# Count-block ring deepened from four to six slots, with two slots laid over an idle node buffer, squares scratch moved, and one square root reordered on the scalar engine

A Trainium2 kernel in raw Bass, reviewed for correctness before it was run.

## The reference

~~~python
import numpy as np
import jax
import jax.numpy as jnp
def _softmax(x, axis=-1):
    return jax.nn.softmax(x, axis=axis)
def _gelu(x):
    return jax.nn.gelu(x, approximate=True)
def _silu(x):
    return jax.nn.silu(x)
def _sigmoid(x):
    return jax.nn.sigmoid(x)
def _layernorm(x, axis=-1, eps=1e-05):
    m = jnp.mean(x, axis=axis, keepdims=True)
    v = jnp.var(x, axis=axis, keepdims=True)
    return (x - m) / jnp.sqrt(v + eps)
def _scatter_add(tgt, idx, src, axis=0):
    return tgt.at[idx].add(src)
def _segment_sum(src, seg, n):
    return jax.ops.segment_sum(src, seg, n)
kernel_name = 'mk_gnn_preln_d2_gnn_r8_59654a'
def setup_inputs(seed: int=0):
    np.random.seed(seed)
    _w = jnp.asarray
    def _rec_inputs():
        import jax
        import jax.numpy as jnp
        _gk = jax.random.key(seed)
        x = -0.0005121 + 1.001 * jax.random.normal(jax.random.fold_in(_gk, 1), (6250, 64), jnp.float32)
        src = jax.random.randint(jax.random.fold_in(_gk, 2), (200000,), 0, 6250, jnp.int32)
        dst = jax.random.randint(jax.random.fold_in(_gk, 3), (200000,), 0, 6250, jnp.int32)
        _o = jnp.argsort(dst, stable=True)
        src = src[_o]
        dst = dst[_o]
        edge_attr_8 = jax.random.uniform(jax.random.fold_in(_gk, 12), (200000, 8), jnp.float32, 0.0, 1)
        edge_attr_9 = 0.00031416 + 0.999952 * jax.random.normal(jax.random.fold_in(_gk, 13), (200000, 9), jnp.float32)
        return (x, src, dst, edge_attr_8, edge_attr_9)
    x, src, dst, edge_attr_8, edge_attr_9 = _rec_inputs()
    def _L0_gnn_setup():
        import jax, jax.numpy as jnp
        import numpy as np
        N = 6250
        E = 150000
        D_IN = 64
        D_H = 64
        L = 3
        TAU = 1.0
        EPS = 1e-30
        LN_EPS = 1e-05
        ALPHA = 0.5
        def scatter_logsumexp(src, index, n, tau=TAU, eps=EPS):
            scaled = src.astype(jnp.float32) / tau
            max_val = jax.ops.segment_max(scaled, index, num_segments=n)
            exp_val = jnp.exp(scaled - max_val[index])
            sum_exp = jax.ops.segment_sum(exp_val, index, num_segments=n)
            deg = jnp.bincount(index, length=n)
            has_nbr = (deg > 0)[:, None]
            max_safe = jnp.where(has_nbr, max_val, 0.0)
            out = tau * (max_safe + jnp.log(jnp.maximum(sum_exp, eps)))
            return jnp.where(has_nbr, out, 0.0).astype(src.dtype)
        def layer_norm(h, gamma, beta):
            mu = jnp.mean(h, axis=-1, keepdims=True)
            var = jnp.var(h, axis=-1, keepdims=True)
            return (h - mu) * jax.lax.rsqrt(var + LN_EPS) * gamma + beta
        key = jax.random.key(seed)
        ks = jax.random.split(key, 8)
        x = jax.random.normal(ks[0], (N, D_IN), dtype=jnp.float32)
        edge_src = jax.random.randint(ks[1], (E,), 0, N)
        edge_dst = jax.random.randint(ks[2], (E,), 0, N)
        s_in = 1.0 / np.sqrt(D_IN)
        s_l = 1.0 / np.sqrt(2 * D_H)
        W_in = jax.random.uniform(ks[3], (D_H, D_IN), minval=-s_in, maxval=s_in, dtype=jnp.float32)
        b_in = jax.random.uniform(ks[4], (D_H,), minval=-s_in, maxval=s_in, dtype=jnp.float32)
        W_l = jax.random.uniform(ks[5], (L, D_H, 2 * D_H), minval=-s_l, maxval=s_l, dtype=jnp.float32)
        b_l = jax.random.uniform(ks[6], (L, D_H), minval=-s_l, maxval=s_l, dtype=jnp.float32)
        gamma_l = jnp.ones((L, D_H), dtype=jnp.float32)
        beta_l = jnp.zeros((L, D_H), dtype=jnp.float32)
        return {'x': x, 'edge_src': edge_src, 'edge_dst': edge_dst, 'W_in': W_in, 'b_in': b_in, 'W_l': W_l, 'b_l': b_l, 'gamma_l': gamma_l, 'beta_l': beta_l}
    _L0_gnn_all = _L0_gnn_setup()
    _L0_gnn_in = {k: v for k, v in _L0_gnn_all.items() if k in ('W_in', 'b_in', 'W_l', 'b_l', 'gamma_l', 'beta_l')}
    del _L0_gnn_all
    def _L1_gnn_setup():
        import jax, jax.numpy as jnp
        import numpy as np
        N_NODES = 6250
        N_EDGES = 100000
        NODE_DIM = 64
        SH_DIM = 9
        RADIAL_DIM = 8
        HIDDEN_DIM = 128
        LN_EPS = 1e-05
        def _linear_init(key, fan_in, fan_out):
            kw, kb = jax.random.split(key)
            bound = 1.0 / np.sqrt(fan_in)
            W = jax.random.uniform(kw, (fan_in, fan_out), minval=-bound, maxval=bound, dtype=jnp.float32)
            b = jax.random.uniform(kb, (fan_out,), minval=-bound, maxval=bound, dtype=jnp.float32)
            return (W, b)
        def _layernorm(x, g, b):
            mu = jnp.mean(x, axis=-1, keepdims=True)
            var = jnp.var(x, axis=-1, keepdims=True)
            return (x - mu) * jax.lax.rsqrt(var + LN_EPS) * g + b
        key = jax.random.key(seed)
        ks = jax.random.split(key, 12)
        node_feats = jax.random.normal(ks[0], (N_NODES, NODE_DIM), dtype=jnp.float32)
        edge_index = jax.random.randint(ks[1], (2, N_EDGES), 0, N_NODES, dtype=jnp.int64)
        edge_sh = jax.random.normal(ks[2], (N_EDGES, SH_DIM), dtype=jnp.float32)
        edge_radial = jax.random.uniform(ks[3], (N_EDGES, RADIAL_DIM), dtype=jnp.float32)
        msg_in = NODE_DIM + SH_DIM + RADIAL_DIM
        W1, b1 = _linear_init(ks[4], msg_in, HIDDEN_DIM)
        W2, b2 = _linear_init(ks[5], HIDDEN_DIM, HIDDEN_DIM)
        W3, b3 = _linear_init(ks[6], HIDDEN_DIM, NODE_DIM)
        U1, ub1 = _linear_init(ks[7], 2 * NODE_DIM, HIDDEN_DIM)
        ln1_g = jnp.ones((HIDDEN_DIM,), jnp.float32)
        ln1_b = jnp.zeros((HIDDEN_DIM,), jnp.float32)
        U2, ub2 = _linear_init(ks[8], HIDDEN_DIM, NODE_DIM)
        ln2_g = jnp.ones((NODE_DIM,), jnp.float32)
        ln2_b = jnp.zeros((NODE_DIM,), jnp.float32)
        G, gb = _linear_init(ks[9], 2 * NODE_DIM, NODE_DIM)
        return dict(node_feats=node_feats, edge_index=edge_index, edge_sh=edge_sh, edge_radial=edge_radial, W1=W1, b1=b1, W2=W2, b2=b2, W3=W3, b3=b3, U1=U1, ub1=ub1, ln1_g=ln1_g, ln1_b=ln1_b, U2=U2, ub2=ub2, ln2_g=ln2_g, ln2_b=ln2_b, G=G, gb=gb)
    _L1_gnn_all = _L1_gnn_setup()
    _L1_gnn_in = {k: v for k, v in _L1_gnn_all.items() if k in ('W1', 'b1', 'W2', 'b2', 'W3', 'b3', 'U1', 'ub1', 'ln1_g', 'ln1_b', 'U2', 'ub2', 'ln2_g', 'ln2_b', 'G', 'gb')}
    del _L1_gnn_all
    return {'x': x, 'src': src, 'dst': dst, 'edge_attr_8': edge_attr_8, 'edge_attr_9': edge_attr_9, 'L0_gnn_W_in': _L0_gnn_in['W_in'], 'L0_gnn_b_in': _L0_gnn_in['b_in'], 'L0_gnn_W_l': _L0_gnn_in['W_l'], 'L0_gnn_b_l': _L0_gnn_in['b_l'], 'L0_gnn_gamma_l': _L0_gnn_in['gamma_l'], 'L0_gnn_beta_l': _L0_gnn_in['beta_l'], 'L1_gnn_W1': _L1_gnn_in['W1'], 'L1_gnn_b1': _L1_gnn_in['b1'], 'L1_gnn_W2': _L1_gnn_in['W2'], 'L1_gnn_b2': _L1_gnn_in['b2'], 'L1_gnn_W3': _L1_gnn_in['W3'], 'L1_gnn_b3': _L1_gnn_in['b3'], 'L1_gnn_U1': _L1_gnn_in['U1'], 'L1_gnn_ub1': _L1_gnn_in['ub1'], 'L1_gnn_ln1_g': _L1_gnn_in['ln1_g'], 'L1_gnn_ln1_b': _L1_gnn_in['ln1_b'], 'L1_gnn_U2': _L1_gnn_in['U2'], 'L1_gnn_ub2': _L1_gnn_in['ub2'], 'L1_gnn_ln2_g': _L1_gnn_in['ln2_g'], 'L1_gnn_ln2_b': _L1_gnn_in['ln2_b'], 'L1_gnn_G': _L1_gnn_in['G'], 'L1_gnn_gb': _L1_gnn_in['gb']}
def reference(x, src, dst, edge_attr_8, edge_attr_9, L0_gnn_W_in, L0_gnn_b_in, L0_gnn_W_l, L0_gnn_b_l, L0_gnn_gamma_l, L0_gnn_beta_l, L1_gnn_W1, L1_gnn_b1, L1_gnn_W2, L1_gnn_b2, L1_gnn_W3, L1_gnn_b3, L1_gnn_U1, L1_gnn_ub1, L1_gnn_ln1_g, L1_gnn_ln1_b, L1_gnn_U2, L1_gnn_ub2, L1_gnn_ln2_g, L1_gnn_ln2_b, L1_gnn_G, L1_gnn_gb):
    import jax
    import jax.numpy as jnp
    def _L0_gnn_ref(x, edge_src, edge_dst, W_in, b_in, W_l, b_l, gamma_l, beta_l):
        import jax, jax.numpy as jnp
        import numpy as np
        N = 6250
        E = 150000
        D_IN = 64
        D_H = 64
        L = 3
        TAU = 1.0
        EPS = 1e-30
        LN_EPS = 1e-05
        ALPHA = 0.5
        def scatter_logsumexp(src, index, n, tau=TAU, eps=EPS):
            scaled = src.astype(jnp.float32) / tau
            max_val = jax.ops.segment_max(scaled, index, num_segments=n)
            exp_val = jnp.exp(scaled - max_val[index])
            sum_exp = jax.ops.segment_sum(exp_val, index, num_segments=n)
            deg = jnp.bincount(index, length=n)
            has_nbr = (deg > 0)[:, None]
            max_safe = jnp.where(has_nbr, max_val, 0.0)
            out = tau * (max_safe + jnp.log(jnp.maximum(sum_exp, eps)))
            return jnp.where(has_nbr, out, 0.0).astype(src.dtype)
        def layer_norm(h, gamma, beta):
            mu = jnp.mean(h, axis=-1, keepdims=True)
            var = jnp.var(h, axis=-1, keepdims=True)
            return (h - mu) * jax.lax.rsqrt(var + LN_EPS) * gamma + beta
        h = x @ W_in.T + b_in
        for i in range(L):
            src_feat = h[edge_src]
            agg = scatter_logsumexp(src_feat, edge_dst, N)
            hc = jnp.concatenate([h, agg], axis=-1)
            h_new = hc @ W_l[i].T + b_l[i]
            h_new = jax.nn.relu(layer_norm(h_new, gamma_l[i], beta_l[i]))
            h = ALPHA * h + (1.0 - ALPHA) * h_new
        return h
    def _L1_gnn_ref(node_feats, edge_index, edge_sh, edge_radial, W1, b1, W2, b2, W3, b3, U1, ub1, ln1_g, ln1_b, U2, ub2, ln2_g, ln2_b, G, gb):
        import jax, jax.numpy as jnp
        import numpy as np
        N_NODES = 6250
        N_EDGES = 100000
        NODE_DIM = 64
        SH_DIM = 9
        RADIAL_DIM = 8
        HIDDEN_DIM = 128
        LN_EPS = 1e-05
        def _linear_init(key, fan_in, fan_out):
            kw, kb = jax.random.split(key)
            bound = 1.0 / np.sqrt(fan_in)
            W = jax.random.uniform(kw, (fan_in, fan_out), minval=-bound, maxval=bound, dtype=jnp.float32)
            b = jax.random.uniform(kb, (fan_out,), minval=-bound, maxval=bound, dtype=jnp.float32)
            return (W, b)
        def _layernorm(x, g, b):
            mu = jnp.mean(x, axis=-1, keepdims=True)
            var = jnp.var(x, axis=-1, keepdims=True)
            return (x - mu) * jax.lax.rsqrt(var + LN_EPS) * g + b
        src, dst = (edge_index[0], edge_index[1])
        msg_input = jnp.concatenate([node_feats[src], edge_sh, edge_radial], axis=-1)
        h = jax.nn.silu(msg_input @ W1 + b1)
        h = jax.nn.silu(h @ W2 + b2)
        messages = h @ W3 + b3
        aggregated = jax.ops.segment_sum(messages, dst, num_segments=node_feats.shape[0])
        update_input = jnp.concatenate([node_feats, aggregated], axis=-1)
        gate = jax.nn.sigmoid(update_input @ G + gb)
        u = jax.nn.silu(_layernorm(update_input @ U1 + ub1, ln1_g, ln1_b))
        update = _layernorm(u @ U2 + ub2, ln2_g, ln2_b)
        return node_feats + gate * update
    edge_index = jnp.stack([src, dst])
    h = jnp.maximum(_layernorm(x, axis=-1), 0.0)
    x = x + _L0_gnn_ref(h, src, dst, L0_gnn_W_in, L0_gnn_b_in, L0_gnn_W_l, L0_gnn_b_l, L0_gnn_gamma_l, L0_gnn_beta_l)
    h = jnp.maximum(_layernorm(x, axis=-1), 0.0)
    x = x + _L1_gnn_ref(h, edge_index, edge_attr_9, edge_attr_8, L1_gnn_W1, L1_gnn_b1, L1_gnn_W2, L1_gnn_b2, L1_gnn_W3, L1_gnn_b3, L1_gnn_U1, L1_gnn_ub1, L1_gnn_ln1_g, L1_gnn_ln1_b, L1_gnn_U2, L1_gnn_ub2, L1_gnn_ln2_g, L1_gnn_ln2_b, L1_gnn_G, L1_gnn_gb)
    return x
_drawn_inputs = setup_inputs
def setup_inputs(seed=0):
    import zlib
    import numpy as np
    out = dict(_drawn_inputs(seed))
    spreads = {'L0_gnn_gamma_l': (1.0, 0.2),
     'L0_gnn_beta_l': (0.0, 0.1),
     'L1_gnn_ln1_g': (1.0, 0.2),
     'L1_gnn_ln1_b': (0.0, 0.314),
     'L1_gnn_ln2_g': (1.0, 0.2),
     'L1_gnn_ln2_b': (0.0, 0.281)}
    factors = {'edge_attr_8': 8.0,
     'edge_attr_9': 4.286,
     'L0_gnn_b_in': 7.227,
     'L0_gnn_b_l': 4.424,
     'L1_gnn_b1': 2.959,
     'L1_gnn_ub1': 3.36,
     'L1_gnn_gb': 8.0}
    for name, (base, spread) in spreads.items():
        noise = np.random.default_rng([zlib.crc32(name.encode()), seed]).standard_normal(out[name].shape)
        drawn = base * np.exp(spread * noise) if base else spread * noise
        out[name] = jnp.asarray(drawn.astype(out[name].dtype))
    for name, factor in factors.items():
        out[name] = (out[name] * factor).astype(out[name].dtype)
    return out
~~~

## The kernel before

This version passed the check below.

Parts that the change does not touch are left out, as marked.

~~~python
from contextlib import ExitStack
import concourse.bass as bass
from concourse import mybir
F32 = mybir.dt.float32
BF16 = mybir.dt.bfloat16
FP16 = mybir.dt.float16
I32 = mybir.dt.int32
U32 = mybir.dt.uint32
ALU = mybir.AluOpType
ACT = mybir.ActivationFunctionType
AX = mybir.AxisListType
P = 128
N_NODES, D, HID = 6250, 64, 128
N_EDGES, N_ATTR, LAYERS = 200000, 17, 3
J = -(-N_NODES // P)
NPAD = P * J
GT = 7
NG = J // GT
TB = 4
BE = TB * P
SLOTS = 4
BODY = SLOTS * BE
NB = -(-N_EDGES // BODY)
EPAD = NB * BODY
ET = EPAD // P
WD = 8
NW = NPAD // WD
WB = P // WD
WT = 3
WE = WT * P
GE = 32
EROWS = EPAD // GE - P // GE + 1
WG = 7
WQ = NW // WG
WCOLS = WD * J
WSLOTS = 4
QUAD = WSLOTS * WT
DVE_HOTS = QUAD - 1
QUADS = WB // WSLOTS
RING = 4
BODIES = J // RING
PARTS = 3
HALVES = (0, (J + 1) // 2), ((J + 1) // 2, J)
MAX_WINDOW = WE - GE + 1
MAX_RANGE = 40.0
NORM_MAX = 8.0
LN_EPS = 1e-5
SUM_EPS = 1e-30
LEAST_SUM = 1e-18
BIG = 1e30
DMA = 16
W_COLS, _at = {}, 0
for _name, _rows, _cols in [("w_l", 2 * D, LAYERS * D), ("w_in", D, D), ("W1x", D, HID), ("W1e", N_ATTR, HID),
                            ("W2", HID, HID), ("W3", HID, D), ("U1", 2 * D, HID), ("U2", HID, D), ("G", 2 * D, D),
                            ("b2", HID, 1), ("ln1_g", HID, 1), ("ln1_b", HID, 1)]:
    W_COLS[_name] = (_at, _rows, _cols)
    _at += _cols
W_TOTAL = _at
# ... lines 59 to 64 left out
V_TOTAL = _at
def build(nc, x_in, dst_in, prev_in, first_in, src_in, srcl_in, attr_in, w_in, v_in, out):
    with ExitStack() as ctx:
        def sb(name, shape, dt=F32):
            return ctx.enter_context(nc.sbuf_tensor(name, shape, dt))
        def sem(name):
            return ctx.enter_context(nc.semaphore(name))
        h_tab = nc.dram_tensor("h_tab", (NPAD, D), F32).ap()
        p_tab = nc.dram_tensor("p_tab", (NPAD, HID), F32).ap()
        scan_rows = nc.dram_tensor("scan_rows", (EPAD, P), F32).ap()
        drop_d = nc.dram_tensor("drop_d", (1, EPAD + BODY), F32).ap()
        keep_d = nc.dram_tensor("keep_d", (1, EPAD + BODY), F32).ap()
        edge_d = nc.dram_tensor("edge_d", (EPAD // GE, GE), I32).ap()
        edge_w = nc.dram_tensor("edge_w", (EROWS, P), I32).ap()
        count_d = nc.dram_tensor("count_d", (J, P, J * P), FP16).ap()
# ... lines 80 to 89 left out
        ybuf = sb("ybuf", [P, J, D])
        wide = sb("wide", [P, J, P])
        ends = sb("ends", [P, J, P])
        mean, var, rstd, end_tile, end_f, start_f, has, degree = (sb(n, [P, J]) for n in (
            "mean", "var", "rstd", "end_tile", "end_f", "start_f", "has", "degree"))
# ... lines 95 to 103 left out
        node_no, after_node, sign_sum = (sb(n, [P, J]) for n in ("node_no", "after_node", "sign_sum"))
        iota_w, iota_s = sb("iota_w", [P, WCOLS], FP16), sb("iota_s", [P, P, QUAD], BF16)
        extreme = sb("extreme", [P, 2 * D])
        diag = sb("diag", [P, 2 * D])
# ... lines 108 to 111 left out
        arena = sb("arena", [P, 20400])
        def carve(at, n, parts=P):
            return arena[0:parts, at:at + n]
        rows = carve(0, BODY).rearrange("p (k t f) -> p k t f", k=SLOTS, t=TB)
        outrow = carve(2048, BODY).rearrange("p (k t f) -> p k t f", k=SLOTS, t=TB)
        segmask = carve(4096, BODY).rearrange("p (k e) -> p k e", k=SLOTS)
        scan = carve(6144, BODY + 1)
        top = carve(8208, BODY + 1, D)
        bufA = carve(10272, BODY).rearrange("p (k e) -> p k e", k=SLOTS)
        bufB = carve(12320, BODY).rearrange("p (k e) -> p k e", k=SLOTS)
        attrT = carve(14368, BODY, N_ATTR).rearrange("p (k e) -> p k e", k=SLOTS)
        dst_l, prev_l, src_l = (carve(at, ET).bitcast(I32) for at in (10272, 12320, 14368))
        drop_l, keep_l, starts, pack = carve(0, ET), carve(2048, ET), carve(4096, ET), carve(6144, ET).bitcast(I32)
        firsts = carve(8208, ET).bitcast(I32)
        NE = WG * WE
        win_edges = carve(16416, NE, WQ).bitcast(I32)
        iota_i = carve(16416 + NE, WCOLS).bitcast(I32)
        win_rows, win_end_rows = (carve(at, WG * P, WQ).bitcast(I32).rearrange("p (c e) -> p c e", c=WG)
                                  for at in (16416, 16416 + NE + WCOLS))
        win_upto = carve(0, WG * P, WQ).rearrange("p (c e) -> p c e", c=WG)
        key_a, key_b = carve(0, NE, WQ), carve(NE, NE, WQ)
        BLK = J * P
        blocks = carve(0, RING * BLK // 2).bitcast(FP16).rearrange("p (r a d) -> p r a d", r=RING, a=J)
        at = RING * BLK // 2
        keyT_a = carve(at, WT * NW).rearrange("p (i w) -> p i w", i=WT)
        keyT_b = carve(at + WT * NW, WT * (NW + WSLOTS) // 2).bitcast(BF16).rearrange("p (w i) -> p w i", i=WT)
        hot_a = carve(at + 2 * WT * NW, WSLOTS * WT * WCOLS // 2).bitcast(BF16)\
            .rearrange("p (s i c) -> p s i c", s=WSLOTS, i=WT)
        hot_b = carve(at + 2 * WT * NW + WSLOTS * WT * WCOLS // 2, QUAD * P // 2).bitcast(BF16)\
            .rearrange("p (c n) -> p c n", n=QUAD), \
            carve(at + WT * NW + WT * (NW + WSLOTS) // 2, QUAD * P // 2).bitcast(BF16).rearrange("p (c n) -> p c n", n=QUAD)
        squares = stage[:, :, :, :].rearrange("p s t f -> p (s t f)")[:, 0:WCOLS // 2].bitcast(BF16)
        first_parts = carve(2 * BLK // 2, J * PARTS * D // 2).bitcast(BF16).rearrange("p (a c) -> p a c", a=J)
        parts = carve(at, J * PARTS * D // 2).bitcast(BF16).rearrange("p (a c) -> p a c", a=J)
        ps = ctx.enter_context(nc.psum_tensor("ps", [P, 8, 512], F32))
        xT = [ps[:, k, :] for k in range(SLOTS)]
        back = [ps[:, SLOTS + k, :] for k in range(SLOTS)]
        def W(name):
            a, r, c = W_COLS[name]
            return weights[0:r, a:a + c]
        def V(name, a=0, n=None):
            s, c = V_COLS[name]
            return rowvec[:, s + a:s + a + (c if n is None else n)]
        dst_tiles = dst_in.rearrange("o (t e) -> (o t) e", e=P)
        loaded = sem("loaded")
# ... lines 157 to 160 left out
        tile_known, tile_fetched = sem("tile_known"), sem("tile_fetched")
        end_known, start_summed, ends_known = (sem(n) for n in ("end_known", "start_summed", "ends_known"))
        pack_ready, pack_stored = sem("pack_ready"), sem("pack_stored")
        rows_stored = sem("rows_stored")
# ... lines 165 to 176 left out
        src_hot_ready, act_hot_ready, square_ready = (sem(n) for n in ("src_hot_ready", "act_hot_ready", "square_ready"))
        block_stored = [sem(f"block_stored{r}") for r in range(2)]
        block_loaded = [sem(f"block_loaded{r}") for r in range(RING)]
        exp_in, exp_done, rest_ready, part_done, parts_ready, block_used, sums_read = (sem(n) for n in (
            "exp_in", "exp_done", "rest_ready", "part_done", "parts_ready", "block_used", "sums_read"))
# ... lines 182 to 217 left out
        G_IN, G_LAYER = 0, NG
        G_TABLE, G_SUM, G_UPDATE, G_OUT = (NG * (1 + LAYERS + n) for n in range(4))
# ... lines 220 to 222 left out
        NORM_IN, NORM_L, NORM_P, NORM_U, NORM_O = 1, 2, 2 + LAYERS, 3 + LAYERS, 4 + LAYERS
# ... lines 224 to 226 left out
        LOADS = 5
        @block.sync
        def _(sp):
# ... lines 230 to 265 left out
                store_h()
                with sp.Fori(0, LAYERS) as l:
                    with sp.Fori(0, NB) as i:
                        c = l * NB + i
                        for k in range(SLOTS):
                            sp.wait_ge(e0.fall_done, SLOTS * c + k + 1)
                            sp.dma_start(segmask[0:D, k, :],
                                         drop_d[:, bass.ds((i + 1) * BODY + k * BE, BE)].partition_broadcast(D))\
                              .then_inc(e0.mask_loaded[k], DMA)
                        store_rows(e0, c, i)
                    sp.wait_ge(h_ready, l + 2)
                    store_h()
                for k in range(SLOTS):
                    sp.wait_ge(e0.mask_loaded[k], DMA * (LAYERS * NB + 1))
            def by_counts():
                def store_block(j, r, n):
                    sp.wait_ge(block_part, (WB // 2) * (j + 1))
                    sp.dma_start(count_d[bass.ds(j, 1), :, :].rearrange("o p c -> (o p) c"),
                                 blocks[:, r, :, :].rearrange("p a d -> p (a d)")).then_inc(block_stored[r], DMA)
                    sp.wait_ge(block_stored[r], DMA * n)
                    sp.sem_inc(block_free, 1)
                with sp.Fori(0, J // 2) as i:
                    for r in range(2):
                        store_block(2 * i + r, r, i + 1)
                store_block(J - 1, 0, J // 2 + 1)
                def load_block(l, j, r):
                    sp.wait_ge(block_used, l * J + j + 1)
                    sp.dma_start(blocks[:, r, :, :].rearrange("p a d -> p (a d)"),
                                 count_d[bass.ds(j, 1), :, :].rearrange("o p c -> (o p) c"))\
                      .then_inc(block_loaded[r], DMA)
                with sp.Fori(0, LAYERS - 1) as m:
                    l = m + 1
                    sp.wait_ge(block_used, l * J + RING)
                    sp.sem_inc(alone["sp"], 1)
                    with sp.Fori(0, BODIES) as i:
                        for r in range(RING):
                            load_block(l, RING * i + r, r)
                    load_block(l, J - 1, 0)
            sp.wait_ge(way_known, 1)
            counts = sp.to_reg(sp.value_load(use_counts[0:1, 0:1], min_val=0, max_val=1))
            with sp.If_ne(counts, 0):
                by_counts()
            with sp.Else():
                by_edges()
            sp.wait_ge(x_ready, 1)
            for k in range(SLOTS):
                sp.dma_start(segmask[:, k, :], keep_d[:, k * BE:(k + 1) * BE].partition_broadcast(P))\
                  .then_inc(e1.mask_loaded[k], DMA)
                sp.dma_start(attrT[:, k, :], attr_in[:, k * BE:(k + 1) * BE]).then_inc(attr_loaded[k], DMA)
            with sp.Fori(0, NG) as g:
                sp.wait_ge(node_used, G_TABLE + g + 3)
                sp.dma_start(p_tab.rearrange("(j p) d -> p j d", p=P)[:, bass.ds(g * GT, GT), :], wide[:, bass.ds(g * GT, GT), :])\
                  .then_inc(p_stored, DMA)
            with sp.Fori(0, NB) as i:
# ... lines 320 to 336 left out
        def _(pool):
# ... lines 338 to 403 left out
            pool.wait_ge(ends_known, 1)
            pool.wait_ge(p_stored, NG * DMA)
            with pool.Fori(0, NB) as i:
                for k in range(SLOTS):
# ... lines 408 to 423 left out
        def _(pe):
            def turn(n, s, width):
# ... lines 426 to 428 left out
                for t in range(GT):
                    last = pe.transpose(ps[0:width, 2 * s + t // TB, (t % TB) * P:(t % TB + 1) * P],
                                        stage[:, s, t, 0:width], ident[:, :])
                last.then_inc(node_turned, 1)
            def multiply(n, s, width, products, slots):
                pe.wait_ge(node_copied, n + 3)
                pe.wait_ge(node_used, n + 3 - slots)
                bank = 4 + 2 * s if slots == 2 else 4
                for w, cols in products:
# ... lines 438 to 441 left out
                    bank += 2
                last.then_inc(node_product, 1)
            def node_phase(n0, width, products, slots=2):
                turn(n0, 0, width)
# ... lines 446 to 457 left out
            def node_starts():
                pe.wait_ge(end_known, 1)
                pe.matmul(ps[:, 2, 0:J], shift[:, :], end_f[:, :], start=True, stop=False, skip_group_check=True)
                pe.matmul(ps[:, 2, 1:J], wrap[:, :], end_f[:, 0:J - 1], start=False, stop=True, skip_group_check=True)\
                  .then_inc(start_summed, 1)
            node_phase(G_IN, D, [(W("w_in"), D)])
            pe.wait_ge(ext_ready, 1)
            pe.transpose(ps[:, 0, 0:P], extreme[:, :], ident[:, :]).then_inc(ext_turned, 1)
            pe.wait_ge(diag_ready, 2)
            pe.matmul(ps[:, 1, 0:P], ones[:, :], diag[:, :], start=True, stop=True).then_inc(ext_spread, 1)
            pe.matmul(ps[:, 2, 0:1], ones[:, :], peak[:, 3:4], start=True, stop=True).then_inc(ext_spread, 1)
            def layer_product(l):
                node_phase(l * NG + G_LAYER, 2 * D, [(weights[:, bass.ds(l * D + W_COLS["w_l"][0], D)], D)])
            def by_edges():
                node_starts()
                pe.wait_ge(starts_read, 1)
                with pe.Fori(0, LAYERS) as l:
                    with pe.Fori(0, NB) as i:
                        c = l * NB + i
                        b = c * SLOTS
                        for k in range(SLOTS):
                            pe.wait_ge(e0.gathered[k], TB * DMA * (c + 1))
                            pe.wait_ge(e0.term_done, b + k + 1)
                            for t in range(TB):
                                last = pe.matmul(xT[k][0:D, t * P:(t + 1) * P], rows[:, k, t, 0:D], ident[:, :],
                                                 start=(t == 0), stop=(t == TB - 1), skip_group_check=True)
                            last.then_inc(e0.xt_done, 1)
                        for k in range(SLOTS):
                            pe.wait_ge(e0.top_done, b + k + 1)
# ... lines 487 to 489 left out
                        for k in range(SLOTS):
                            pe.wait_ge(e0.scan_done, b + k + 1 + SLOTS)
                            pe.wait_ge(e0.out_ready, b + k + 1)
                            pe.sem_inc(alone["pe"], 1)
                            for t in range(TB):
                                o = k * BE + t * P + 1
                                pe.transpose(back[k][:, t * P:t * P + D], top[:, o:o + P], ident[0:D, 0:D])
                                last = pe.transpose(back[k][:, t * P + D:(t + 1) * P], scan[0:D, o:o + P], ident[0:D, 0:D])
                            last.then_inc(e0.back_done, 1)
                    layer_product(l)
            def by_counts():
                pe.wait_ge(keys_ready, 2)
                for n, (key, i) in enumerate((key, i) for key in (key_a, key_b) for i in range(WT)):
                    if n >= 2:
                        pe.wait_ge(keys_copied, 2 * (n - 1))
                    for g in range(WG):
                        last = pe.transpose(ps[:, 2 * (n % 2) + g // 4, (g % 4) * WQ:(g % 4 + 1) * WQ],
                                            key[:, g * WE + i * P:g * WE + (i + 1) * P], ident[0:WQ, 0:WQ])
                    last.then_inc(keys_turned, 1)
                def block_sums(j, r, rhs, a0=0, a1=J):
                    for a in range(a0, a1):
                        last = pe.matmul(ps[:, r % 2, 0:PARTS * D], blocks[:, r, a, :], rhs[:, a, :],
                                         start=(a == 0), stop=(a == J - 1), skip_group_check=True)
                    if a1 == J:
                        last.then_inc(block_used, 1)
                def count_windows(j, q):
                    pe.wait_ge(src_hot_ready, QUADS * j + q + 1)
                    for s in range(WSLOTS):
                        w = WB * j + WSLOTS * q + s
                        if s % 2 == 0:
                            pe.wait_ge(bank_free, (WB // 2) * j + (WSLOTS // 2) * q + s // 2 + 1)
                        pe.wait_ge(hot_ready, DVE_HOTS * (QUADS * j + q) + min(WT * (s + 1), DVE_HOTS))
                        if s == WSLOTS - 1:
                            pe.wait_ge(act_hot_ready, QUADS * j + q + 1)
                        for i in range(WT):
                            last = pe.matmul(ps[:, 4 + s, 0:WCOLS], hot_b[q % 2][:, :, s * WT + i], hot_a[:, s, i, :],
                                             start=(i == 0), stop=(i == WT - 1))
                        last.then_inc(win_counted, 1)
                def first_sums_ready(j):
                    pe.wait_ge(block_part, (WB // 2) * (j + 1))
                    pe.wait_ge(sums_read, j + 1)
                def later_sums(l, j, r, n):
                    pe.wait_ge(sums_read, l * J + j + 1)
                    pe.wait_ge(block_loaded[r], DMA * n)
                    block_sums(j, r, parts)
                pe.sem_inc(block_used, RING)
                pe.sem_inc(win_counted, WSLOTS)
                for q in range(QUADS):
# ... lines 538 to 552 left out
                with pe.Fori(0, LAYERS - 1) as m:
# ... lines 554 to 556 left out
                    with pe.Fori(0, BODIES) as i:
                        for r in range(RING):
                            later_sums(l, RING * i + r, r, (BODIES + (r == 0)) * m + i + 1)
                    later_sums(l, J - 1, 0, (BODIES + 1) * (m + 1))
                    layer_product(l)
# ... lines 562 to 568 left out
            with pe.Fori(0, NB) as i:
                b = i * SLOTS
                for k in range(SLOTS):
# ... lines 572 to 575 left out
                    for t in range(TB):
                        last = pe.matmul(xT[k][:, t * P:(t + 1) * P], rows[:, k, t, :], ident[:, :],
                                         start=False, stop=(t == TB - 1), skip_group_check=True)
                    last.then_inc(e1.xt_done, 1)
                for k in range(SLOTS):
                    pe.wait_ge(e1.silu1_done, b + k + 1)
                    pe.matmul(xT[k], W("W2"), bufA[:, k, :], start=True, stop=True).then_inc(e1.w2_done, 1)
                for k in range(SLOTS):
                    pe.wait_ge(e1.scan_done, b + k + 1 + SLOTS)
                    pe.wait_ge(e1.out_ready, b + k + 1)
                    for t in range(TB):
                        o = k * BE + t * P + 1
                        last = pe.transpose(back[k][:, t * P:(t + 1) * P], scan[:, o:o + P], ident[:, :])
                    last.then_inc(e1.back_done, 1)
            node_phase(G_SUM, HID, [(W("W3"), D)])
            node_phase(G_UPDATE, 2 * D, [(W("U1"), HID), (W("G"), D)], slots=1)
            node_phase(G_OUT, HID, [(W("U2"), D)])
        @block.scalar
        def _(act):
# ... lines 595 to 599 left out
            def node_phase(n0, width, **func):
# ... lines 601 to 603 left out
                copy_turned(n0 + NG - 1, 0, width, **func)
            def sqrt(n):
                act.wait_ge(var_ready, n)
                act.activation(rstd[:, :], var[:, :], ACT.Sqrt).then_inc(sd_ready, 1)
# ... lines 608 to 632 left out
            BEFORE = 28
            for j in range(BEFORE):
                search(j)
            sqrt(NORM_IN)
            node_phase(G_IN, D, func=ACT.Relu)
            for j in range(BEFORE, J):
                search(j)
            def layer_product(l):
                act.wait_ge(floored, l + 1)
                act.activation(ends[:, :, D:P], ends[:, :, D:P], ACT.Ln).then_inc(ln_done, 1)
                node_phase(l * NG + G_LAYER, 2 * D)
                sqrt(NORM_L + l)
            def by_edges():
                with act.Fori(0, LAYERS) as l:
# ... lines 647 to 657 left out
            def by_counts():
                for n, (key, i) in enumerate((key, i) for key in (keyT_a, keyT_b.rearrange("p w i -> p i w")) for i in range(WT)):
                    act.wait_ge(keys_turned, n + 1)
                    for h, (g0, g1) in enumerate(((0, 4), (4, WG))):
                        act.activation(key[:, i, g0 * WQ:g1 * WQ], ps[:, 2 * (n % 2) + h, 0:(g1 - g0) * WQ], ACT.Copy)\
                            .then_inc(keys_copied, 1)
                act.sem_inc(block_free, 2)
                act.sem_inc(bank_free, WSLOTS // 2)
                def exponential(l, out):
                    for n, (a, b) in enumerate(HALVES):
                        act.wait_ge(exp_in, 2 * l + n + 1)
                        act.activation(ends[:, a:b, 0:D], ybuf[:, a:b, :], ACT.Exp)
                        act.activation(out[:, a:b, 0:D], ybuf[:, a:b, :], ACT.Exp).then_inc(exp_done, 1)
                    for n, (a, b) in enumerate(HALVES):
                        act.wait_ge(rest_ready, 2 * l + n + 1)
                        act.activation(out[:, a:b, D:2 * D], ybuf[:, a:b, :], ACT.Copy).then_inc(part_done, 1)
                def fill_block(j, r, last=False):
                    act.wait_ge(block_free, j + 1)
                    act.wait_ge(block_used, j + RING - 1)
                    for m in range(WB // 2):
                        two = 4 + 2 * (m % 2)
                        act.wait_ge(win_counted, WB * j + 2 * (m + 1) + WSLOTS)
                        act.activation(blocks[:, r, :, 2 * m * WD:2 * (m + 1) * WD].rearrange("p a (w d) -> p a w d", w=2),
                                       ps[:, two:two + 2, 0:WCOLS].rearrange("p w (d a) -> p a w d", a=J), ACT.Copy)\
                            .then_inc(block_part, 1)
                        act.wait_ge(block_part, (WB // 2) * j + m + 1)
                        act.sem_inc(bank_free, 1)
                        if m % 2 == 1 and not (last and m == WB // 2 - 1):
                            one_hot(QUADS * j + m // 2 + 1)
                def one_hot(n):
                    act.wait_ge(win_counted, WSLOTS * (n + 1))
                    act.activation(squares, iota_w[:, :], ACT.Square, scale=-1.0,
                                   bias=keyT_a[:, WT - 1, bass.ds(WSLOTS * n + WSLOTS - 1, 1)]).then_inc(square_ready, 1)
                    act.wait_ge(square_ready, n + 1)
                    act.activation(hot_a[:, WSLOTS - 1, WT - 1, :], squares, ACT.Relu, scale=-1.0, bias=ones[:, 0:1])\
                        .then_inc(act_hot_ready, 1)
                exponential(0, first_parts)
                one_hot(0)
                with act.Fori(0, J // 2) as i:
                    for r in range(2):
                        fill_block(2 * i + r, r)
                fill_block(J - 1, 0, last=True)
                layer_product(0)
                with act.Fori(0, LAYERS - 1) as m:
# ... lines 702 to 705 left out
            with act.If_ne(counts, 0):
                by_counts()
            with act.Else():
                by_edges()
            sqrt(NORM_P)
            node_phase(G_TABLE, D, func=ACT.Relu)
            with act.Fori(0, NB) as i:
                b = i * SLOTS
                for k in range(SLOTS):
                    act.wait_ge(e1.xt_done, b + k + 1 + SLOTS)
                    act.activation(bufA[:, k, :], xT[k], ACT.Silu).then_inc(e1.silu1_done, 1)
                for k in range(SLOTS):
                    act.wait_ge(e1.w2_done, b + k + 1)
                    act.wait_ge(e1.scan_done, b + k + 1)
                    act.activation(bufB[:, k, :], xT[k], ACT.Silu, bias=W("b2")).then_inc(e1.silu2_done, 1)
                copy_out(e1, i)
            node_phase(G_SUM, HID)
            node_phase(G_UPDATE, 2 * D)
            act.wait_ge(gate_in, 1)
            act.activation(ybuf[:, :, :], ybuf[:, :, :], ACT.Sigmoid).then_inc(gate_done, 1)
            sqrt(NORM_U)
            node_phase(G_OUT, HID, func=ACT.Silu, scale=W("ln1_g"), bias=W("ln1_b"))
            sqrt(NORM_O)
        @block.vector
        def _(dve):
            class Chain:
                def __init__(self, s, base=0):
                    self.s, self.base, self.n = s, base, 0
                def __call__(self, ins):
                    self.n += 1
                    ins.then_inc(self.s, 1)
                    dve.wait_ge(self.s, self.base + self.n)
            def per_node(a, n):
                return a.unsqueeze(2).to_broadcast([P, a.shape[1], n])
            def per_feature(a, reps):
                return a.unsqueeze(1).to_broadcast([P, reps, a.shape[1]])
            def center(link, a):
                r, n, width = a.shape
                m = var[0:r, 0:n]
# ... lines 745 to 762 left out
            def product(bank, cols):
                return ps[:, bank:bank + 2, :].rearrange("p b c -> p (b c)")[:, 0:GT * cols]\
                    .rearrange("p (t c) -> p t c", c=cols)
            def node_phase(n0, stage_group, use_group, square=None):
                def restage(g, s):
                    dve.wait_ge(node_turned, n0 + g - 1)
                    stage_in(g, s)
                def use(g, s):
                    dve.wait_ge(node_product, n0 + g + 3)
                    use_group(g, s).then_inc(node_used, 1)
                    if square:
                        first, v, squared = square
                        dve.wait_ge(node_used, n0 + g + 3)
                        dve.tensor_tensor(group(squared, g), group(v, g), group(v, g), ALU.mult).then_inc(squares_summed, 1)
# ... lines 777 to 781 left out
                stage_in(1, 1)
                with dve.Fori(0, (NG - 3) // 2) as i:
                    for s in range(2):
                        restage(2 * i + s + 2, s)
# ... lines 786 to 789 left out
                use(NG - 1, 0)
                dve.wait_ge(node_used, n0 + NG + 2)
                if square:
                    dve.wait_ge(squares_summed, 2 * (square[0] + NG))
                dve.sem_inc(alone["dve"], 1)
            dve.sem_inc(node_used, 2)
# ... lines 796 to 871 left out
            def node_ends():
                link = Chain(degrees_ready)
                dve.wait_ge(tile_fetched, J * DMA)
                link(dve.tensor_tensor(wide[:, :, :], wide[:, :, :].bitcast(I32), per_node(node_no[:, :], P), ALU.is_le))
                link(dve.tensor_reduce(var[:, :], wide[:, :, :], AX.X, ALU.add))
                dve.scalar_tensor_tensor(end_f[:, :], end_tile[:, :], float(P), var[:, :], ALU.mult, ALU.add).then_inc(end_known, 1)
                dve.wait_ge(end_known, 1)
                link(dve.tensor_scalar(var[:, :], end_f[:, :], -1.0, 0.0, ALU.add, ALU.max))
                dve.tensor_copy(end_idx[:, :], var[:, :]).then_inc(ends_known, 1)
                dve.wait_ge(start_summed, 1)
                dve.tensor_copy(start_f[:, :], ps[:, 2, 0:J]).then_inc(starts_read, 1)
                dve.wait_ge(starts_read, 1)
                link(dve.tensor_tensor(degree[:, :], end_f[:, :], start_f[:, :], ALU.subtract))
# ... lines 885 to 890 left out
            dve.wait_ge(ext_turned, 1)
            link(dve.tensor_reduce(rstd[:, 0:1], ps[:, 0, 0:P], AX.X, ALU.max))
            dve.tensor_scalar(diag[:, :], ident[:, :], rstd[:, 0:1], None, ALU.mult).then_inc(diag_ready, 2)
            dve.wait_ge(ext_spread, 2)
            link(dve.tensor_copy(diag[:, :], ps[:, 1, 0:2 * D]))
            link(dve.tensor_copy(shift_c[:, :], diag[:, 0:D]))
            link(dve.tensor_tensor(diag[:, 0:D], diag[:, 0:D], diag[:, D:2 * D], ALU.add))
            link(dve.tensor_reduce(rstd[:, 0:1], diag[:, 0:D], AX.X, ALU.max))
            link(dve.tensor_scalar(rstd[:, 0:1], rstd[:, 0:1], MAX_RANGE, None, ALU.is_le))
            link(dve.tensor_scalar(rstd[:, 1:2], ps[:, 2, 0:1], 0.0, None, ALU.is_equal))
            link(dve.tensor_tensor(rstd[:, 0:1], rstd[:, 0:1], rstd[:, 1:2], ALU.mult))
            dve.tensor_copy(use_counts[:, :], rstd[:, 0:1]).then_inc(way_known, 1)
            dve.wait_ge(way_known, 1)
            center_link = Chain(centered)
            for a in (W("w_l"), V("b_l")):
                center(center_link, a.rearrange("p (l c) -> p l c", l=LAYERS))
            def find_tiles():
                link = Chain(node_tiles)
                dve.wait_ge(nodes_searched, J)
                link(dve.tensor_scalar(mean[:, :], sign_sum[:, :], -0.5, ET / 2 - 1.0, ALU.mult, ALU.add))
                link(dve.tensor_scalar(mean[:, :], mean[:, :], 0.0, None, ALU.max))
                link(dve.tensor_copy(end_tile[:, :], mean[:, :]))
                dve.tensor_copy(end_idx[:, :], mean[:, :]).then_inc(tile_known, 1)
            def layer_tail(l):
                link = Chain(chain["l"], l * LAYER_LINKS)
                bias = rowvec[:, bass.ds(l * D + V_COLS["b_l"][0], D)]
                def stage_group(g, s):
                    dve.tensor_copy(stage[:, s, :, 0:D], group(hbuf, g))
                    return dve.tensor_tensor(stage[:, s, :, D:2 * D], group(ends, g)[:, :, 0:D],
                                             per_node(has[:, bass.ds(g * GT, GT)], D), ALU.mult)
                node_phase(l * NG + G_LAYER, stage_group,
                           lambda g, s: dve.tensor_tensor(group(ybuf, g), product(4 + 2 * s, D), per_feature(bias, GT), ALU.add),
                           square=(l * NG, ybuf, wide[:, :, 0:D]))
                inverse_deviation(link, NORM_L + l, D)
                scale_by_rstd(link, ybuf[:, :, :], D)
                for name, op in (("gamma", ALU.mult), ("beta", ALU.add)):
                    row = rowvec[:, bass.ds(l * D + V_COLS[name][0], D)]
                    link(dve.tensor_tensor(ybuf[:, :, :], ybuf[:, :, :], per_feature(row, J), op))
                link(dve.tensor_scalar(ybuf[:, :, :], ybuf[:, :, :], 0.0, 0.5, ALU.max, ALU.mult))
                dve.scalar_tensor_tensor(hbuf[:, :, :], hbuf[:, :, :], 0.5, ybuf[:, :, :], ALU.mult, ALU.add)\
                    .then_inc(h_ready, 1)
                dve.wait_ge(h_ready, l + 2)
                dve.sem_inc(alone["dve"], 1)
                assert link.n == LAYER_LINKS
            def by_edges():
                find_tiles()
                node_ends()
                dve.memset(top[:, 0:1], 0.0).then_inc(e0.top_carried, 1)
                dve.memset(scan[:, 0:1], 0.0).then_inc(e0.scan_carried, 1)
                with dve.Fori(0, LAYERS) as l:
                    with dve.Fori(0, NB) as i:
                        c = l * NB + i
                        b = c * SLOTS
                        for k in range(SLOTS):
# ... lines 945 to 949 left out
                            if k == 0:
                                dve.wait_ge(e0.top_carried, c + 1)
                            else:
                                dve.wait_ge(e0.top_done, b + k)
                            dve.tensor_tensor_scan(top[:, lo + 1:hi + 1], mask, xT[k][0:D, :], top[:, lo:lo + 1],
# ... lines 955 to 961 left out
                        for k in range(SLOTS):
# ... lines 963 to 965 left out
                            if k == 0:
                                dve.wait_ge(e0.scan_carried, c + 1)
                            else:
                                dve.wait_ge(e0.scan_done, b + k + SLOTS)
                            dve.tensor_tensor_scan(scan[0:D, lo + 1:hi + 1], bufA[0:D, k, :], bufB[0:D, k, :],
# ... lines 971 to 974 left out
                    dve.wait_ge(e0.ends_fetched, (l + 1) * (J * DMA))
                    dve.tensor_scalar(ends[:, :, D:P], ends[:, :, D:P], SUM_EPS, None, ALU.max).then_inc(floored, 1)
                    dve.wait_ge(ln_done, l + 1)
                    link(dve.tensor_tensor(ends[:, :, 0:D], ends[:, :, 0:D], ends[:, :, D:P], ALU.add))
                    dve.sem_inc(alone["dve"], 1)
                    layer_tail(l)
                dve.wait_ge(h_stored, DMA * (LAYERS + 1))
            def by_counts():
# ... lines 983 to 992 left out
                def make_parts(l, out):
# ... lines 994 to 997 left out
                    for n, (a, b) in enumerate(HALVES):
                        dve.wait_ge(exp_done, 2 * l + n + 1)
                        dve.tensor_tensor(ybuf[:, a:b, :], ends[:, a:b, 0:D], part[0][:, a:b, :], ALU.subtract).then_inc(rest_ready, 1)
                    for n, (a, b) in enumerate(HALVES):
                        dve.wait_ge(part_done, 2 * l + n + 1)
                        dve.tensor_tensor(part[2][:, a:b, :], ybuf[:, a:b, :], part[1][:, a:b, :], ALU.subtract).then_inc(parts_ready, 1)
                def read_sums(l, j, r):
                    dve.wait_ge(block_used, l * J + j + 1 + RING)
                    dve.tensor_reduce(ends[:, bass.ds(j, 1), D:P].rearrange("p o d -> p (o d)"),
                                      ps[:, r % 2, 0:PARTS * D].rearrange("p (n d) -> p d n", n=PARTS), AX.X, ALU.add)\
                        .then_inc(sums_read, 1)
                def aggregate(l):
                    link = Chain(chain["agg"], 2 * l)
                    dve.wait_ge(sums_read, J * (l + 1) + 2)
                    dve.tensor_scalar(ends[:, :, D:P], ends[:, :, D:P], LEAST_SUM, None, ALU.max).then_inc(floored, 1)
                    dve.wait_ge(ln_done, l + 1)
                    link(dve.tensor_tensor(ends[:, :, 0:D], ends[:, :, D:P], per_feature(shift_c[:, :], J), ALU.add))
# ... lines 1015 to 1125 left out
LAYER_LINKS = 5
WAY_LINKS = 10
def kernel(**inputs):
# ... lines 1129 to 1159 left out
    args = [nc.dram_tensor(n, t.shape, mybir.dt.from_np(t.dtype), kind="ExternalInput").ap() for n, t in arrays.items()]
    out = nc.dram_tensor("out", (P, J, D), F32, kind="ExternalOutput").ap()
# ... lines 1162 to 1165 left out
~~~

## The change

In layers 1 and 2 of the count path, the 49 stored count blocks stream back from DRAM through a ring of SBUF slots. The change deepens that ring from four slots to six so that loads run further ahead of the matmuls. Four slots stay in the arena, and two are FP16 views over `wide`, which the layers no longer need because the squares for the layer norm now go to `ends[:, :, D:P]`. The scalar engine also takes the square root for the update norm before the gate's sigmoid, so that the vector engine gets its deviation sooner.

~~~diff
--- before.py
+++ after.py
@@ -36,9 +36,10 @@
 WSLOTS = 4
 QUAD = WSLOTS * WT
 DVE_HOTS = QUAD - 1
 QUADS = WB // WSLOTS
-RING = 4
+RING = 6
+ARENA_SLOTS = 4
 BODIES = J // RING
 PARTS = 3
 HALVES = (0, (J + 1) // 2), ((J + 1) // 2, J)
 MAX_WINDOW = WE - GE + 1
@@ -130,10 +131,13 @@
                                   for at in (16416, 16416 + NE + WCOLS))
         win_upto = carve(0, WG * P, WQ).rearrange("p (c e) -> p c e", c=WG)
         key_a, key_b = carve(0, NE, WQ), carve(NE, NE, WQ)
         BLK = J * P
-        blocks = carve(0, RING * BLK // 2).bitcast(FP16).rearrange("p (r a d) -> p r a d", r=RING, a=J)
-        at = RING * BLK // 2
+        at = ARENA_SLOTS * BLK // 2
+        over_wide = wide[:, :, :].rearrange("p j f -> p (j f)")
+        blocks = [(carve(r * BLK // 2, BLK // 2) if r < ARENA_SLOTS else
+                   over_wide[:, (r - ARENA_SLOTS) * BLK // 2:(r - ARENA_SLOTS + 1) * BLK // 2])
+                  .bitcast(FP16).rearrange("p (a d) -> p a d", a=J) for r in range(RING)]
         keyT_a = carve(at, WT * NW).rearrange("p (i w) -> p i w", i=WT)
         keyT_b = carve(at + WT * NW, WT * (NW + WSLOTS) // 2).bitcast(BF16).rearrange("p (w i) -> p w i", i=WT)
         hot_a = carve(at + 2 * WT * NW, WSLOTS * WT * WCOLS // 2).bitcast(BF16)\
             .rearrange("p (s i c) -> p s i c", s=WSLOTS, i=WT)
@@ -280,20 +284,21 @@
             def by_counts():
                 def store_block(j, r, n):
                     sp.wait_ge(block_part, (WB // 2) * (j + 1))
                     sp.dma_start(count_d[bass.ds(j, 1), :, :].rearrange("o p c -> (o p) c"),
-                                 blocks[:, r, :, :].rearrange("p a d -> p (a d)")).then_inc(block_stored[r], DMA)
+                                 blocks[r].rearrange("p a d -> p (a d)")).then_inc(block_stored[r], DMA)
                     sp.wait_ge(block_stored[r], DMA * n)
                     sp.sem_inc(block_free, 1)
                 with sp.Fori(0, J // 2) as i:
                     for r in range(2):
                         store_block(2 * i + r, r, i + 1)
                 store_block(J - 1, 0, J // 2 + 1)
                 def load_block(l, j, r):
                     sp.wait_ge(block_used, l * J + j + 1)
-                    sp.dma_start(blocks[:, r, :, :].rearrange("p a d -> p (a d)"),
+                    sp.dma_start(blocks[r].rearrange("p a d -> p (a d)"),
                                  count_d[bass.ds(j, 1), :, :].rearrange("o p c -> (o p) c"))\
                       .then_inc(block_loaded[r], DMA)
+                sp.wait_ge(end_known, 1)
                 with sp.Fori(0, LAYERS - 1) as m:
                     l = m + 1
                     sp.wait_ge(block_used, l * J + RING)
                     sp.sem_inc(alone["sp"], 1)
@@ -507,9 +512,9 @@
                                             key[:, g * WE + i * P:g * WE + (i + 1) * P], ident[0:WQ, 0:WQ])
                     last.then_inc(keys_turned, 1)
                 def block_sums(j, r, rhs, a0=0, a1=J):
                     for a in range(a0, a1):
-                        last = pe.matmul(ps[:, r % 2, 0:PARTS * D], blocks[:, r, a, :], rhs[:, a, :],
+                        last = pe.matmul(ps[:, r % 2, 0:PARTS * D], blocks[r][:, a, :], rhs[:, a, :],
                                          start=(a == 0), stop=(a == J - 1), skip_group_check=True)
                     if a1 == J:
                         last.then_inc(block_used, 1)
                 def count_windows(j, q):
@@ -676,9 +681,9 @@
                     act.wait_ge(block_used, j + RING - 1)
                     for m in range(WB // 2):
                         two = 4 + 2 * (m % 2)
                         act.wait_ge(win_counted, WB * j + 2 * (m + 1) + WSLOTS)
-                        act.activation(blocks[:, r, :, 2 * m * WD:2 * (m + 1) * WD].rearrange("p a (w d) -> p a w d", w=2),
+                        act.activation(blocks[r][:, :, 2 * m * WD:2 * (m + 1) * WD].rearrange("p a (w d) -> p a w d", w=2),
                                        ps[:, two:two + 2, 0:WCOLS].rearrange("p w (d a) -> p a w d", a=J), ACT.Copy)\
                             .then_inc(block_part, 1)
                         act.wait_ge(block_part, (WB // 2) * j + m + 1)
                         act.sem_inc(bank_free, 1)
@@ -720,11 +725,11 @@
                     act.activation(bufB[:, k, :], xT[k], ACT.Silu, bias=W("b2")).then_inc(e1.silu2_done, 1)
                 copy_out(e1, i)
             node_phase(G_SUM, HID)
             node_phase(G_UPDATE, 2 * D)
+            sqrt(NORM_U)
             act.wait_ge(gate_in, 1)
             act.activation(ybuf[:, :, :], ybuf[:, :, :], ACT.Sigmoid).then_inc(gate_done, 1)
-            sqrt(NORM_U)
             node_phase(G_OUT, HID, func=ACT.Silu, scale=W("ln1_g"), bias=W("ln1_b"))
             sqrt(NORM_O)
         @block.vector
         def _(dve):
@@ -919,9 +924,9 @@
                     return dve.tensor_tensor(stage[:, s, :, D:2 * D], group(ends, g)[:, :, 0:D],
                                              per_node(has[:, bass.ds(g * GT, GT)], D), ALU.mult)
                 node_phase(l * NG + G_LAYER, stage_group,
                            lambda g, s: dve.tensor_tensor(group(ybuf, g), product(4 + 2 * s, D), per_feature(bias, GT), ALU.add),
-                           square=(l * NG, ybuf, wide[:, :, 0:D]))
+                           square=(l * NG, ybuf, ends[:, :, D:P]))
                 inverse_deviation(link, NORM_L + l, D)
                 scale_by_rstd(link, ybuf[:, :, :], D)
                 for name, op in (("gamma", ALU.mult), ("beta", ALU.add)):
                     row = rowvec[:, bass.ds(l * D + V_COLS[name][0], D)]
~~~

## The check

The check is the build for the chip, then a run in the instruction-level simulator with its race detector on. The run must end, and the outputs must be finite and agree with the reference within bounds. The ways it can end:

A. it passes
B. a data race: two accesses to the same memory (SBUF, PSUM or DRAM) that nothing orders, a PSUM bank conflict among them
C. a semaphore race: a wait that different increments can meet, or an increment or clear that is not ordered with a wait and can change what the wait sees
D. deadlock or hang: instructions wait on each other for ever, whether the build finds the cycle, the simulator stops, or the run times out
E. NaN or inf turns up in an output or on the way
F. wrong values: finite, but they differ from the reference by more than the check allows
G. a read of memory that was never written or still holds another tile's data, or an access out of bounds
H. the build refuses the kernel: no space, an operand or instruction that the hardware rules do not allow, or a check of the builder such as low-precision accumulation
I. the chip stops the program with an error

## The review, before the run

**Geometry.** `J` = 49 and `BLK` = 6272 FP16 values, which is 3136 fp32 columns. `wide` has 49·128 = 6272 fp32 columns, so slots 4 and 5 take 0:3136 and 3136:6272 and fit exactly. `at = ARENA_SLOTS * BLK // 2` is still 12544, so the keys, hots and `parts` do not move. `first_parts` still lies over slots 2 and 3, which are loaded only after layer 0. Every visible use of `blocks` was turned into `blocks[r]`.

**Trip counts.** `BODIES` = 49 // 6 = 8, and 8·6 = 48 leaves block 48 for slot 0, as `load_block(l, J - 1, 0)` says. `block_loaded[0]` gets 9 loads a layer and the others get 8, which matches `(BODIES + (r == 0)) * m + i + 1` and `(BODIES + 1) * (m + 1)`.

**`block_used`.** It is primed with `RING` = 6.
- A load of (l, j) waits for l·49 + j + 1, so all blocks through l·49 + j − 6 are used, for j ≥ 6 the slot's previous tenant among them. Block 48 waits until block 42 is used.
- The layer gate `l * J + RING` is 55 for l = 1, which is exactly 6 + 49.
- `fill_block` waits for `j + RING - 1`, so block j − 2 is used, as its two slots need.
- `read_sums` waits for `l * J + j + 1 + RING`, so its own block is finished.

**PSUM banks.** Block sums use bank `r % 2`. Six is even, so this still equals j % 2, and the `sums_read` waits protect the same bank as before.

**`wide` as a load target.** The visible earlier users are the tile gather and `node_ends`. DVE waits `tile_fetched`, compares in place and reduces, each step closed by `link`. Only then does the instruction carrying `end_known` run. The new `sp.wait_ge(end_known, 1)` therefore orders the gather and both DVE passes before the first load. The count path must reach `node_ends` before `layer_tail(0)`, since that stages with `has`. The wait before layer 1 therefore closes no cycle.

**`wide` after the layers.** The table phase fills `wide` again. DVE has by then met the last `block_used` through `read_sums`. That covers PE's reads of slots 4 and 5 and, through `block_loaded`, the DMA writes. PE waits for each slot's full multiple of 16, which the Trainium skill's "DMA: Bandwidth & Descriptors" gives as the sign that all data has landed.

**Squares in `ends[:, :, D:P]`.** ACT's `Ln` on these columns is closed by `ln_done`, and DVE's add that reads them is closed by `link` before `layer_tail`. Staging reads only columns 0:D. The phase ends on `squares_summed`, so the next layer's `read_sums` writes after the squares have been reduced. In the edge path the next gather into `ends` follows `h_ready` and the store of h. Shape, dtype and arithmetic are the same as in `wide`.

**Scalar reorder.** `sqrt(NORM_U)` now precedes the wait on `gate_in`. This hangs only if DVE waits for `gate_done`, directly or through another engine, before it raises `var_ready` for `NORM_U`. That DVE tail is not shown. In the reference the gate is an operand of the final product alone, so a late wait is the natural order. The old order also proves that `gate_in` does not depend on the NORM_U `sd_ready`. The reorder leaves the counts of `var_ready` and `sd_ready` unchanged.

**Uninitialised reads.** Each load fills all 6272 FP16 values per partition of its slot, so no matmul meets an unwritten word of `wide`.

**Resources.** SBUF does not grow. Two more DMA semaphores are made, and the unrolled loop bodies grow from four blocks to six. Nothing visible puts either past a limit.

**Least trusted place.** The DVE tail around `gate_done` comes first, and after it any unseen use of `wide` as scratch inside the count path. `LAYER_LINKS = 5` leaves `inverse_deviation` and `scale_by_rstd` only two links between them, and the visible part code works in `ybuf`, `ends` and `parts`. That makes a hidden use unlikely.

A 84%, B 5%, C 1%, D 5%, E 1%, F 1%, G 1%, H 2%, I 0%.
Forecast: A.

## The result

The version passed the check.

## Which parts matter

Each of these was run through the same check:

- the change without its part at lines 134 to 135 (from `blocks = carve(0, RING * BLK // 2).bitcast(FP16).rearrange("p (r a d) `) of the kernel before: was refused by the build ("IndexError: slice (Some(18816), Some(21168), None) for dimension 1 is out of range [0, 20400] for [128, 20400] /   line 1164, in kernel: build(nc, *args, out) /   line 137, in build: keyT_a = carve(at, WT * NW).rearrange("p (i w) -> p i w", i=WT)")

## Why

**Room for six slots.** This is the one place that a run with a part left out decides. `BLK` is 49·128 = 6272 FP16 values, or 3136 fp32 columns. With all six slots in the arena, `at` would be 6·3136 = 18816. `keyT_a` would then need `WT * NW` = 3·784 = 2352 columns and end at 21168, past the 20400 columns of `arena`. The run without the new `blocks` list and `at` was refused with exactly those numbers. `at = ARENA_SLOTS * BLK // 2` keeps everything behind the ring at 12544, and slots 4 and 5 fill the 6272 columns of `wide` exactly.

**Squares and early loads.** The layer gate `sp.wait_ge(block_used, l * J + RING)` needs 55 for l = 1. The prime is 6, so it opens once all 49 blocks of layer 0 are used. The loads of blocks 0 to 5 wait for 50 to 55, so all six may be issued at once, slots 4 and 5 included. DVE may still be ahead of, or inside, `layer_tail(0)`. Squares left in `wide[:, :, 0:D]` would then have shared bytes with the loads, with nothing in the printed code to order the two. That variant was not run.

`ends[:, :, D:P]` is free at that point. The add that reads it is closed by `link`, and staging reads only `group(ends, g)[:, :, 0:D]`. The phase closes on `squares_summed`, before the next layer's `read_sums` writes there.

**First tenants of `wide`.** `node_ends` compares and reduces `wide` under `link`, and only the next instruction raises `end_known`. `sp.wait_ge(end_known, 1)` puts the gather and both passes before the first load. In code order, SP's wait stands after the last `store_block` and before its first `load_block`. On the printed lines the holder, DVE's `node_ends`, raises `end_known` after the tile fetch and before it waits for the PE sums of starts, and needs no layer-1 block for it. Its call in the count path is not printed. Leaving this wait out was not run.

**Slot reuse.** A load waits for `l * J + j + 1`. With a prime of 6 this means that blocks through l·49 + j − 6 are used, so the slot's former tenant is done. Block 48 goes to slot 0, whose former tenant is block 42. At the start of layer 2, block 0 follows block 48 in slot 0. The per-block wait alone would reach only block 43 of layer 1, and the layer gate covers the rest. A prime left at 4 would have starved ACT already: `fill_block` waits for `j + RING - 1`, which is 5 for block 0, and block 0 cannot be used before it is filled. Not run.

**Banks.** `ps[:, r % 2, ...]` alternates by block only because 6 is even. With a ring of 5, blocks 4 and 5 would take slots 4 and 0, and both would land in bank 0. The waits on `sums_read` seem to allow two blocks outstanding, judging by the `+ 2` in `aggregate`. Not run.

**After the layers.** DVE reaches the table phase past the last `read_sums`. That wait implies PE's last use of slots 4 and 5, and through `block_loaded` their last load.

**Square root.** ACT now waits for `var_ready` of `NORM_U` before `gate_in`. This code stands after both branches, and the run ended. So on the simulated run DVE raised that `var_ready` without first needing `gate_done`.

**Not settled.** The branch between `by_counts` and `by_edges` is taken from `use_counts` at run time, and no output printed here says which one ran. If it was `by_edges`, the six-slot ring was built but not exercised, and the ring arguments rest on reading alone. The gain in speed is not shown either.

## On a chip

The Trainium skill's page "ScalarE: Activation LUTs" gives sqrt a loose error budget and advises measuring it. Nothing shown compares the outputs on a chip, or tells whether the deeper ring saves time there.

## The review in hindsight

The forecast was right. Its central arguments were the count of `block_used` with its new prime of 6 (the layer gate at 55, block 48 following block 42 in slot 0) and `wide` freed by `end_known`. The pass bears them out only if the count path ran.

Two gaps remain. The review showed that the squares are safe in `ends[:, :, D:P]`, but not why they had to leave `wide`: all six loads of layer 1 can be issued before `layer_tail(0)` has finished. It also noted that the keys "do not move" without working out that six arena slots would end `keyT_a` at 21168, past 20400, which is the one fact the run with a part left out tested.

The remark that "The old order also proves that `gate_in` does not depend on the NORM_U `sd_ready`" is true but does not bear on the new order. What mattered there was whether `var_ready` depends on `gate_done`, which the review did name as its least trusted place. It did not say that the path is chosen at run time.

## What to carry to other kernels

When a ring is deepened, list everything its depth constant feeds. Here it also placed the buffers behind the ring, and the run that kept the old layout was refused for overrunning the arena by 768 columns. Split such a constant when only some slots live in the old place. Keep one completion semaphore per slot in flight and wait for its full multiple of 16, as the Trainium skill's DMA page advises.
